# Moving the two layer-norm normalise steps ("center" and "finish") from the Vector engine to GpSimd, with a reordered closing plan

A Trainium2 kernel in raw Bass, reviewed for correctness before it was run.

## The reference

~~~python
import numpy as np
import jax
import jax.numpy as jnp
def _softmax(x, axis=-1):
    return jax.nn.softmax(x, axis=axis)
def _gelu(x):
    return jax.nn.gelu(x, approximate=True)
def _silu(x):
    return jax.nn.silu(x)
def _sigmoid(x):
    return jax.nn.sigmoid(x)
def _layernorm(x, axis=-1, eps=1e-05):
    m = jnp.mean(x, axis=axis, keepdims=True)
    v = jnp.var(x, axis=axis, keepdims=True)
    return (x - m) / jnp.sqrt(v + eps)
def _scatter_add(tgt, idx, src, axis=0):
    return tgt.at[idx].add(src)
def _segment_sum(src, seg, n):
    return jax.ops.segment_sum(src, seg, n)
kernel_name = 'mk_prb_d1_jaxref_r4_20470c'
def setup_inputs(seed: int=0):
    np.random.seed(seed)
    _w = jnp.asarray
    def _L0_attn_setup():
        import math
        import jax, jax.numpy as jnp
        import numpy as np
        N_HEADS = 16
        NUM_BUCKETS = 32
        MAX_DISTANCE = 128
        ROTARY_BASE = 10000.0
        def rotate_half(x):
            x1, x2 = jnp.split(x, 2, axis=-1)
            return jnp.concatenate((-x2, x1), axis=-1)
        def rotary_freqs(T, dim):
            inv_freq = 1.0 / ROTARY_BASE ** (jnp.arange(0, dim, 2, dtype=jnp.float32) / dim)
            t = jnp.arange(T, dtype=jnp.float32)
            freqs = jnp.einsum('i,j->ij', t, inv_freq)
            return jnp.concatenate((freqs, freqs), axis=-1)
        def rel_pos_bucket_causal(rel_pos, num_buckets=NUM_BUCKETS, max_distance=MAX_DISTANCE):
            n = jnp.maximum(-rel_pos, 0)
            max_exact = num_buckets // 2
            is_small = n < max_exact
            n_safe = jnp.maximum(n, 1).astype(jnp.float32)
            val_if_large = max_exact + (jnp.log(n_safe / max_exact) / math.log(max_distance / max_exact) * (num_buckets - max_exact)).astype(jnp.int32)
            val_if_large = jnp.minimum(val_if_large, num_buckets - 1)
            return jnp.where(is_small, n, val_if_large)
        key = jax.random.key(seed)
        ks = jax.random.split(key, 10)
        B, T, C = (2, 512, 256)
        s = 0.02
        return {'x': jax.random.normal(ks[0], (B, T, C), dtype=jnp.float32), 'Wq': jax.random.normal(ks[1], (C, C), dtype=jnp.float32) * s, 'bq': jnp.zeros((C,), dtype=jnp.float32), 'Wk': jax.random.normal(ks[2], (C, C), dtype=jnp.float32) * s, 'bk': jnp.zeros((C,), dtype=jnp.float32), 'Wv': jax.random.normal(ks[3], (C, C), dtype=jnp.float32) * s, 'bv': jnp.zeros((C,), dtype=jnp.float32), 'Wp': jax.random.normal(ks[4], (C, C), dtype=jnp.float32) * s, 'bp': jnp.zeros((C,), dtype=jnp.float32), 'rel_bias_table': jax.random.normal(ks[5], (NUM_BUCKETS, N_HEADS), dtype=jnp.float32) * s}
    _L0_attn_in = _L0_attn_setup()
    def _L0_ffn_setup():
        import jax, jax.numpy as jnp
        import numpy as np
        NUM_COLUMNS = 16
        INPUT_DIM = 256
        NUM_NEURONS = 64
        SPARSITY = 0.05
        B, S = (4, 512)
        def _l2norm(v, axis=-1, eps=1e-12):
            n = jnp.sqrt(jnp.sum(v * v, axis=axis, keepdims=True))
            return v / jnp.maximum(n, eps)
        key = jax.random.key(seed)
        ks = jax.random.split(key, 12)
        D, C, N = (INPUT_DIM, NUM_COLUMNS, NUM_NEURONS)
        inp = {'x': jax.random.normal(ks[0], (B, S, D), dtype=jnp.float32), 'col_emb': jax.random.normal(ks[1], (C, D), dtype=jnp.float32) * 0.02, 'gate_w1': jax.random.normal(ks[2], (D, D // 2), dtype=jnp.float32) / np.sqrt(D), 'gate_b1': jnp.zeros((D // 2,), dtype=jnp.float32), 'gate_w2': jax.random.normal(ks[3], (D // 2, C), dtype=jnp.float32) / np.sqrt(D // 2), 'gate_b2': jnp.zeros((C,), dtype=jnp.float32), 'W_cols': jax.random.normal(ks[4], (C, D, N), dtype=jnp.float32) / np.sqrt(D), 'b_cols': jnp.zeros((C, N), dtype=jnp.float32), 'proj_w': jax.random.normal(ks[5], (C * N, D), dtype=jnp.float32) / np.sqrt(C * N), 'proj_b': jnp.zeros((D,), dtype=jnp.float32), 'ln_g': jnp.ones((D,), dtype=jnp.float32), 'ln_b': jnp.zeros((D,), dtype=jnp.float32)}
        return inp
    _L0_ffn_in = _L0_ffn_setup()
    _d = {'L0_attn_x': _L0_attn_in['x'], 'L0_attn_Wq': _L0_attn_in['Wq'], 'L0_attn_bq': _L0_attn_in['bq'], 'L0_attn_Wk': _L0_attn_in['Wk'], 'L0_attn_bk': _L0_attn_in['bk'], 'L0_attn_Wv': _L0_attn_in['Wv'], 'L0_attn_bv': _L0_attn_in['bv'], 'L0_attn_Wp': _L0_attn_in['Wp'], 'L0_attn_bp': _L0_attn_in['bp'], 'L0_attn_rel_bias_table': _L0_attn_in['rel_bias_table'], 'L0_ffn_col_emb': _L0_ffn_in['col_emb'], 'L0_ffn_gate_w1': _L0_ffn_in['gate_w1'], 'L0_ffn_gate_b1': _L0_ffn_in['gate_b1'], 'L0_ffn_gate_w2': _L0_ffn_in['gate_w2'], 'L0_ffn_gate_b2': _L0_ffn_in['gate_b2'], 'L0_ffn_W_cols': _L0_ffn_in['W_cols'], 'L0_ffn_b_cols': _L0_ffn_in['b_cols'], 'L0_ffn_proj_w': _L0_ffn_in['proj_w'], 'L0_ffn_proj_b': _L0_ffn_in['proj_b'], 'L0_ffn_ln_g': _L0_ffn_in['ln_g'], 'L0_ffn_ln_b': _L0_ffn_in['ln_b']}
    _x0 = _d['L0_attn_x']
    _d['L0_attn_x'] = jax.random.normal(jax.random.fold_in(jax.random.key(seed), 1), (8, 1024, 256), dtype=_x0.dtype)
    del _x0
    return _d
def reference(L0_attn_x, L0_attn_Wq, L0_attn_bq, L0_attn_Wk, L0_attn_bk, L0_attn_Wv, L0_attn_bv, L0_attn_Wp, L0_attn_bp, L0_attn_rel_bias_table, L0_ffn_col_emb, L0_ffn_gate_w1, L0_ffn_gate_b1, L0_ffn_gate_w2, L0_ffn_gate_b2, L0_ffn_W_cols, L0_ffn_b_cols, L0_ffn_proj_w, L0_ffn_proj_b, L0_ffn_ln_g, L0_ffn_ln_b):
    def _L0_attn_ref(x, Wq, bq, Wk, bk, Wv, bv, Wp, bp, rel_bias_table):
        import math
        import jax, jax.numpy as jnp
        import numpy as np
        N_HEADS = 16
        NUM_BUCKETS = 32
        MAX_DISTANCE = 128
        ROTARY_BASE = 10000.0
        def rotate_half(x):
            x1, x2 = jnp.split(x, 2, axis=-1)
            return jnp.concatenate((-x2, x1), axis=-1)
        def rotary_freqs(T, dim):
            inv_freq = 1.0 / ROTARY_BASE ** (jnp.arange(0, dim, 2, dtype=jnp.float32) / dim)
            t = jnp.arange(T, dtype=jnp.float32)
            freqs = jnp.einsum('i,j->ij', t, inv_freq)
            return jnp.concatenate((freqs, freqs), axis=-1)
        def rel_pos_bucket_causal(rel_pos, num_buckets=NUM_BUCKETS, max_distance=MAX_DISTANCE):
            n = jnp.maximum(-rel_pos, 0)
            max_exact = num_buckets // 2
            is_small = n < max_exact
            n_safe = jnp.maximum(n, 1).astype(jnp.float32)
            val_if_large = max_exact + (jnp.log(n_safe / max_exact) / math.log(max_distance / max_exact) * (num_buckets - max_exact)).astype(jnp.int32)
            val_if_large = jnp.minimum(val_if_large, num_buckets - 1)
            return jnp.where(is_small, n, val_if_large)
        B, T, C = x.shape
        H = N_HEADS
        D = C // H
        def heads(y):
            return y.reshape(B, T, H, D).transpose(0, 2, 1, 3)
        q = heads(x @ Wq + bq)
        k = heads(x @ Wk + bk)
        v = heads(x @ Wv + bv)
        freqs = rotary_freqs(T, D)
        cos, sin = (jnp.cos(freqs), jnp.sin(freqs))
        q = q * cos + rotate_half(q) * sin
        k = k * cos + rotate_half(k) * sin
        pos = jnp.arange(T)
        rel_pos = pos[None, :] - pos[:, None]
        bucket = rel_pos_bucket_causal(rel_pos)
        bias = rel_bias_table[bucket]
        bias = bias.transpose(2, 0, 1)
        att = jnp.einsum('bhid,bhjd->bhij', q, k) + bias[None]
        att = att * (1.0 / math.sqrt(D))
        causal = pos[None, :] <= pos[:, None]
        att = jnp.where(causal[None, None], att, -jnp.inf)
        att = jax.nn.softmax(att, axis=-1)
        y = jnp.einsum('bhij,bhjd->bhid', att, v)
        y = y.transpose(0, 2, 1, 3).reshape(B, T, C)
        return y @ Wp + bp
    def _L0_ffn_ref(x, col_emb, gate_w1, gate_b1, gate_w2, gate_b2, W_cols, b_cols, proj_w, proj_b, ln_g, ln_b):
        import jax, jax.numpy as jnp
        import numpy as np
        NUM_COLUMNS = 16
        INPUT_DIM = 256
        NUM_NEURONS = 64
        SPARSITY = 0.05
        B, S = (4, 512)
        def _l2norm(v, axis=-1, eps=1e-12):
            n = jnp.sqrt(jnp.sum(v * v, axis=axis, keepdims=True))
            return v / jnp.maximum(n, eps)
        Bq, Sq, D = x.shape
        C = col_emb.shape[0]
        similarity = jnp.einsum('bsd,cd->bsc', _l2norm(x), _l2norm(col_emb))
        h = jax.nn.gelu(x @ gate_w1 + gate_b1, approximate=False)
        gate_values = jax.nn.sigmoid(h @ gate_w2 + gate_b2)
        logits = similarity + gate_values
        k = max(1, int(C * SPARSITY))
        _, top_idx = jax.lax.top_k(logits, k)
        mask = jnp.sum(jax.nn.one_hot(top_idx, C, dtype=logits.dtype), axis=-2)
        weights = mask * jax.nn.softmax(logits, axis=-1)
        cols = jax.nn.gelu(jnp.einsum('bsd,cdn->bscn', x, W_cols) + b_cols, approximate=False)
        cols = cols * weights[..., None]
        combined = cols.reshape(Bq, Sq, -1)
        y = combined @ proj_w + proj_b + x
        mu = jnp.mean(y, axis=-1, keepdims=True)
        var = jnp.mean((y - mu) ** 2, axis=-1, keepdims=True)
        out = (y - mu) * jax.lax.rsqrt(var + 1e-05) * ln_g + ln_b
        return out
    x = L0_attn_x
    xn = _layernorm(x, axis=-1)
    x = x + _L0_attn_ref(xn, L0_attn_Wq, L0_attn_bq, L0_attn_Wk, L0_attn_bk, L0_attn_Wv, L0_attn_bv, L0_attn_Wp, L0_attn_bp, L0_attn_rel_bias_table) + _L0_ffn_ref(xn, L0_ffn_col_emb, L0_ffn_gate_w1, L0_ffn_gate_b1, L0_ffn_gate_w2, L0_ffn_gate_b2, L0_ffn_W_cols, L0_ffn_b_cols, L0_ffn_proj_w, L0_ffn_proj_b, L0_ffn_ln_g, L0_ffn_ln_b)
    return x
_drawn_inputs = setup_inputs
def setup_inputs(seed=0):
    import zlib
    import numpy as np
    out = dict(_drawn_inputs(seed))
    spreads = {'L0_attn_bq': (0.0, 0.8),
     'L0_attn_bk': (0.0, 0.8),
     'L0_attn_bv': (0.0, 0.503),
     'L0_attn_bp': (0.0, 0.1),
     'L0_ffn_gate_b1': (0.0, 0.8),
     'L0_ffn_gate_b2': (0.0, 0.8),
     'L0_ffn_b_cols': (0.0, 2.0),
     'L0_ffn_proj_b': (0.0, 0.354),
     'L0_ffn_ln_g': (1.0, 0.2),
     'L0_ffn_ln_b': (0.0, 0.1)}
    factors = {'L0_attn_Wq': 8.0,
     'L0_attn_Wk': 8.0,
     'L0_attn_Wv': 8.0,
     'L0_attn_Wp': 3.412,
     'L0_attn_rel_bias_table': 55.95,
     'L0_ffn_col_emb': 8.0,
     'L0_ffn_gate_w1': 8.0,
     'L0_ffn_gate_w2': 8.0,
     'L0_ffn_W_cols': 8.0,
     'L0_ffn_proj_w': 8.0}
    for name, (base, spread) in spreads.items():
        noise = np.random.default_rng([zlib.crc32(name.encode()), seed]).standard_normal(out[name].shape)
        drawn = base * np.exp(spread * noise) if base else spread * noise
        out[name] = jnp.asarray(drawn.astype(out[name].dtype))
    for name, factor in factors.items():
        out[name] = (out[name] * factor).astype(out[name].dtype)
    return out
~~~

## The kernel before

This version passed the check below.

Parts that the change does not touch are left out, as marked.

~~~python
from contextlib import ExitStack
import numpy as np
import concourse.bass as bass
from concourse import mybir
from concourse.alu_op_type import AluOpType as ALU
F32 = mybir.dt.float32
BF16 = mybir.dt.bfloat16
ACT = mybir.ActivationFunctionType
AX = mybir.AxisListType
P = 128
B, T, C = 8, 1024, 256
H, D = 16, 16
GH = 4
NG = H // GH
NT = T // P
CT = 2
CH = CT * P
NC = T // CH
KC = C // P
E = 16
N = 64
EM = E * N // P
BUCKETS = 32
LOWEST = -3.0e38
OFF = -1.0e30
STACK = 6 * D
Q_PARTS = (0, 0, 0, 1, 1, 2)
K_PARTS = (0, 1, 2, 0, 1, 0)
LEAD = NG + 1
HALF = 512
EXTRA = E
QKV = 3 * C + EXTRA
STEPS = [
# ... lines 34 to 37 left out
NS = len(STEPS)
SLOTS = NS * GH
BIASED = [0, 1, 2, 6, 7, 8, 9]
LAST_STEP = (2, NS - 1)
RING = 3
PROBS = 4
SETUP = 4
ROW_TILES = [
# ... lines 46 to 53 left out
EARLY, LATE = range(3), range(3, len(ROW_TILES))
ALL_ROWS = [(h, k) for ks in (EARLY, LATE) for h in range(GH) for k in ks]
FIRST_LATE = (0, LATE[0])
MIDDLE, LAST = (3, 5, 6), (4, 7, 8, 9)
FIRST_ROWS = [(h, k) for ks in (EARLY, MIDDLE, LAST) for h in range(GH) for k in ks]
FIRST_MIDDLE, FIRST_LAST = (0, MIDDLE[0]), (0, LAST[0])
SHEARED = 32
PV_AFTER = 8
SPREAD = 4
SHEAR = 3 * P
N_OFF = 512
CHOSEN_STEPS = 8
NORM_STEPS = 5
M_PIECE = 2
C_PIECES = CT * EM // M_PIECE
N_PIECES = 2
BESIDE = {1: [('columns', 3)],
          2: [('widen', None), ('columns', 4)],
          3: [('keep_rest', None)],
          4: [('columns', 5), ('choice', None)],
          5: [('columns', 6)],
          6: [('columns', 7)],
          7: [('x_turn', None)],
          9: [('y2_stats', None)],
          8: [('mask_turn', None), ('ffn_in', None)],
          10: [('skip', None), ('rest_in', None)],
          11: [('qk_begun', 0), ('qk', 0)],
          12: [('load_q', None), ('v', 0)],
          15: [('qk_begun', 1)],
          16: [('qk', 1)],
          17: [('hidden', None)],
          19: [('v', 1)],
          21: [('gate', None), ('o_turn', 0)],
          23: [('cast', 0)],
          25: [('left', 0), ('middle', 0)],
          26: [('y_turn', 0)],
          28: [('load_k', None), ('project_begun', 0)],
          29: [('project', 0)],
          30: [('cast', 1)],
          31: [('left', 1)],
          32: [('y_turn', 1)],
          34: [('middle', 1)],
          35: [('project_begun', 1)],
          37: [('project', 1)]}
OPENING = [("columns", 0), ("columns", 1), ("columns", 2)]
NEURONS = [("neurons", (k, m)) for k in range(EM // N_PIECES) for m in range(N_PIECES)]
FIRST = ["stats", "center", "x_turn", "qk_begun 0", "qk 0", "qk_begun 1", "qk 1", "turn 1", "v 0", "v 1",
         "hidden", "gate"]
BETWEEN = ["next center", "cast 0", "left 0", "choose", "cast 1", "left 1", "next x_turn", "middle 0", "later stats", "tie",
           "middle 1", "next qk_begun 0", "next qk 0", "choice", "next qk_begun 1", "next qk 1", "next v 0",
           "next turn 1", "next v 1", "next hidden", "mask_turn", "next gate"]
CLOSING = [("load", None), ("load_v", None), ("neurons", (0, 0)), ("neurons", (0, 1)), ("pv", NS - 1), ("o_out", 1),
           ("neurons", (1, 0)), ("neurons", (1, 1)), ("neurons", (2, 0)), ("shift", None),
           ("stats", None), ("choose", None), ("neurons", (2, 1)), ("neurons", (3, 0)), ("finish", None),
           ("neurons", (3, 1)), ("tie", None), ("o_turn", 1), ("shift_turn", None), ("center", None)]
FRONT = {"x_turn", "qk_begun", "qk", "v", "hidden", "gate", "choose", "tie", "cast", "left", "middle"}
FRONT_AHEAD = {"stats", "center"}
FRONT_BEHIND = {"choice", "mask_turn"}
FFN = {"ffn_in", "skip", "neurons"}
FFN_LATER = {"columns", "y2_stats", "finish", "rest_in"}
BANKED = {"x_turn", "qk", "v", "gate", "mask_turn", "o_turn", "shift_turn",
          "columns", "y_turn", "project"}
PE_TIME = {"score": 2, "pv": 9, "columns": 9, "neurons": 10, "x_turn": 4, "qk": 9, "v": 9, "qk_begun": 9,
           "project_begun": 9, "hidden": 9, "mask_turn": 2, "o_turn": 4, "y_turn": 4,
           "project": 9}
DVE_TIME = {"score": 2, "center": 7, "qk": 7, "v": 5, "gate": 1, "choose": 3, "tie": 4, "choice": 3,
            "y2_stats": 10, "mask_turn": 3, "left": 6, "o_turn": 6, "project": 6, "finish": 7, "stats": 10}
def with_rows(plan, first, last, rows):
    spare, most = [], 0
    for at, (stage, arg) in enumerate(plan):
        if first <= at < last:
            dve = 8 if (stage, arg) == ("columns", C_PIECES - 1) else DVE_TIME.get(stage, 0)
            most += PE_TIME.get(stage, 0) - dve + (SPREAD if stage == "score" else 0)
        spare.append(most)
    whole, placed, out = max(spare[first:last]), 0, []
    for at, p in enumerate(plan):
        if at == first:
            out += [("row", row) for row in rows[:2]]
            placed = 2
        if at == last:
            out += [("row", row) for row in rows[placed:]]
            placed = len(rows)
        out.append(p)
        while first <= at < last and placed < len(rows) * spare[at] // whole:
            out.append(("row", rows[placed]))
            placed += 1
    return out
NEEDS = {"qk_begun": "x_turn", "qk": "x_turn", "v": "x_turn", "hidden": "x_turn",
         "project_begun": "y_turn", "project": "y_turn",
         "y_turn": "o_turn", "y2_stats": "columns"}
class Order:
    def __init__(self):
        self.stages, self.banks, self.rings, self.used = [], 0, 0, {}
    def add(self, stage, g, arg=None):
        needs = self.used.get(NEEDS.get(stage))
        if stage == "turn":
            needs = self.used["qk", arg]
        if stage == "gate":
            needs = self.used["hidden"]
        if stage == "pv":
            needs = self.used["score", arg]
        self.stages.append((stage, g, arg, self.banks, self.rings, needs))
        ringed = stage in ("score", "neurons", "hidden")
        self.used[stage] = self.rings if ringed else self.banks
        self.used[stage, arg[0] if stage == "score" else arg] = self.used[stage]
        self.banks += stage in BANKED and not (stage == "columns" and arg < C_PIECES - 1)
        self.rings += ringed and not (stage == "neurons" and arg[1] < N_PIECES - 1)
def iteration(batch):
    o = Order()
    for g in range(NG):
# ... lines 164 to 169 left out
        for i in range(SLOTS):
            s, h = divmod(i, GH)
            plan.append(("score", (s, h)))
            if i >= PV_AFTER and (i - PV_AFTER) % GH == 0:
                done = (i - PV_AFTER) // GH
# ... lines 175 to 242 left out
def layer_kernel(nc, a, out):
    ctx = ExitStack()
    with ctx:
        def sb(name, shape, dt=F32):
            return ctx.enter_context(nc.sbuf_tensor(name, shape, dt))
        def pb(name, shape, dt=F32):
            return ctx.enter_context(nc.psum_tensor(name, shape, dt))
        def sem(name):
            return ctx.enter_context(nc.semaphore(name))
        kept_d = nc.dram_tensor("kept_d", (B, NC, P, 2, CT * C), F32, kind="Internal").ap()
        parts_d = nc.dram_tensor("parts_d", (B, 3, 2 * KC, P, T), BF16, kind="Internal").ap()
        v_d = nc.dram_tensor("v_d", (B, P, NT, C), F32, kind="Internal").ap()
        rest_d = nc.dram_tensor("rest_d", (B, P, NT, C), F32, kind="Internal").ap()
        offsets_d = nc.dram_tensor("offsets_d", (2, H, N_OFF), F32, kind="Internal").ap()
        turns_d = nc.dram_tensor("turns_d", (NC, P, 2, CH), F32, kind="Internal").ap()
        sheared_d = nc.dram_tensor("sheared_d", (2, H, SHEARED, SHEAR), F32, kind="Internal").ap()
# ... lines 259 to 290 left out
        ffn_t = again[:, 1, :].rearrange("p (k n) -> p k n", n=CH)
        def normed(g):
            return (skip, ffn_t) if g == -LEAD else (xn, xn_t)
        rest = sb("rest", [P, CT, C])
# ... lines 295 to 425 left out
        def chunk_of(b, g):
# ... lines 427 to 430 left out
            return fb, c, fb * NC + c
        def ffn_of(b, g, ahead):
            m = g + ahead
            if isinstance(b, int) and b < 0:
# ... lines 435 to 440 left out
        def loaded_group(b, g):
            tb, tg = (0, g + 2) if g < 0 else (b, g + 2) if g + 2 < NG else (b + 1, g + 2 - NG)
            return tb, tg, tb * NG + tg
        def wait(eng, s, value):
            if not isinstance(value, int) or value > 0:
                eng.wait_ge(s, value)
# ... lines 447 to 468 left out
        def _(sp):
# ... lines 470 to 473 left out
            def load_x(fb, c):
                wait(sp, xn_ready, fb * NC + c - 1)
                alone(sp)
                sp.dma_start(x[:, c % 2], x_v[fb, c]).then_inc(x_in[c % 2], 16)
# ... lines 478 to 542 left out
            def body(stages, b, bank_n, ring_n):
                for stage, g, arg, banks, rings, needs in stages:
# ... lines 545 to 588 left out
                    elif stage == "load_v":
                        tb, tg, ti = loaded_group(b, g)
                        sp.wait_ge(v_out, (tb + 1) * (NC * 16))
                        alone(sp)
                        wait(sp, v_aug_ready, ti)
                        alone(sp)
                        sp.dma_start(v_in[:, :, :], v_d[tb, :, :, tg * GH * D:(tg + 1) * GH * D]) \
# ... lines 596 to 600 left out
                    elif stage == "x_turn":
                        if g > -LEAD:
                            sp.wait_ge(bank_drained[i], use + 2)
                            alone(sp)
                            sp.dma_start(kept_d[fb, c], kept[:, :, :]).then_inc(kept_out, 16)
                        if not isinstance(n, int) or n + 2 < B * NC:
                            load_x(*((fb, c + 2) if c + 2 < NC else (fb + 1, c + 2 - NC)))
# ... lines 608 to 620 left out
                    elif stage == "ffn_in":
                        mb, mc, m = ffn_of(b, g, 2)
                        sp.wait_ge(kept_out, m * 16)
                        alone(sp)
                        wait(sp, moments2_ready, m)
                        alone(sp)
                        sp.dma_start(again[:, :, :], kept_d[mb, mc]).then_inc(kept_in, 16)
                    elif stage == "rest_in":
                        mb, mc, m = ffn_of(b, g, 1)
                        wait(sp, rest_out, m * 16)
                        alone(sp)
                        sp.dma_start(rest[:, :, :], x_v[mb, mc]).then_inc(x_again, 16)
                    elif stage == "keep_rest":
                        mb, mc, m = ffn_of(b, g, 0)
                        sp.wait_ge(rest_all, m + 1)
                        alone(sp)
                        sp.dma_start(rest_d[mb, :, mc * CT:(mc + 1) * CT, :], rest[:, :, :]).then_inc(rest_out, 16)
                    elif stage == "shift_turn":
                        sp.wait_ge(bank_drained[i], use + 2)
# ... lines 640 to 666 left out
            sp.wait_ge(rest_out, B * NC * 16)
            sp.wait_ge(kept_out, (B * NC - 1) * 16)
        @block.gpsimd
        def _(pool):
            fills = [(y2[BUCKETS:BUCKETS + 1, 0, 0:H], LOWEST), (power[:, :], -0.5), (maxima[:, :, :], LOWEST)]
            fills += [(stack_k[i][STACK:STACK + 3], 1.0) for i in range(2)]
            assert len(fills) == FILLS
            for k, (dst, value) in enumerate(fills):
                wait(pool, filled, k)
                pool.memset(dst, value).then_inc(filled, 1)
            pool.wait_ge(filled, FILLS)
            pool.wait_ge(qk_weights_in, QK_LOADS * 16)
            sort_weights(pool, 0)
            pool.wait_ge(sorted_ready[0], KC)
            pool.wait_ge(embedded, 1)
            pool.tensor_scalar(norm[0:E, 1, 0:1], norm[0:E, 0, 0:1], 1e-24, None, ALU.max).then_inc(embedded, 1)
            pool.wait_ge(embedded, 2)
            pool.tensor_tensor(norm[0:E, 2, 0:1], norm[0:E, 1, 0:1], power[0:E, 0:1], ALU.pow) \
                .then_inc(embedded, 1)
            pool.wait_ge(embedded, 4)
            def body(stages, b, bank_n, ring_n):
                for stage, g, arg, banks, rings, needs in stages:
                    fb, c, n = chunk_of(b, g)
                    i, use = bank_use(bank_n, banks)
                    bank = bank_pair[i]
                    tile_n = ring_n[0] + rings
                    ab, ag, gi = next_group(b, g)
                    if stage == "stats":
                        wait(pool, rstd_ready, n)
                        pool.wait_ge(moments_ready, n + 1)
                        alone(pool)
                        pool.tensor_scalar(norm[:, 0, :], moments[:, :, 1], 1e-5, None, ALU.add) \
                            .then_inc(norm_step, 1)
                        pool.wait_ge(norm_step, n * NORM_STEPS + 1)
                        pool.tensor_tensor(rstd[:, :], norm[:, 0, :], power[:, :], ALU.pow) \
                            .then_inc(rstd_ready, 1)
                    elif stage == "finish":
                        mb, mc, m = ffn_of(b, g, 1)
                        pool.wait_ge(y2n_ready, m + 1)
                        for t in range(CT):
                            ins = pool.tensor_tensor(y2n[:, t, :], y2n[:, t, :], gain[:, :], ALU.mult)
                        ins.then_inc(scaled, 1)
                        pool.wait_ge(scaled, m + 1)
                        pool.wait_ge(rest_ready, m + 1)
                        pool.tensor_tensor(rest[:, :, :], rest[:, :, :], y2n[:, :, :], ALU.add) \
                            .then_inc(rest_all, 1)
                    elif stage == "x_turn":
                        pool.wait_ge(rstd_ready, n + 1)
                        pool.wait_ge(norm_step, n * NORM_STEPS + 1)
                        pool.tensor_tensor(norm[:, 1, :], rstd[:, :], rstd[:, :], ALU.mult).then_inc(norm_step, 1)
                        pool.wait_ge(norm_step, n * NORM_STEPS + 2)
                        pool.tensor_tensor(norm[:, 2, :], norm[:, 1, :], moments[:, :, 1], ALU.mult) \
                            .then_inc(norm_step, 1)
                        pool.wait_ge(norm_step, n * NORM_STEPS + 3)
                        alone(pool)
                        pool.tensor_scalar(norm[:, 3, :], norm[:, 2, :], float(C), 1e-24, ALU.mult, ALU.max) \
                            .then_inc(norm_step, 1)
                        pool.wait_ge(norm_step, n * NORM_STEPS + 4)
                        alone(pool)
                        wait(pool, chosen, n * CHOSEN_STEPS - (CHOSEN_STEPS - 1))
                        pool.tensor_tensor(norm[:, 4, :], norm[:, 3, :], power[:, :], ALU.pow) \
                            .then_inc(norm_step, 1)
                    elif stage == "skip":
                        mb, mc, m = ffn_of(b, g, 2)
                        if g == -2:
                            pool.wait_ge(weights_in, LOADS * 16)
                            pool.tensor_tensor(b_rest[:, :], b_rest[:, :], result[:, 0, 0, :], ALU.add) \
                                .then_inc(rest_bias, 1)
                            pool.wait_ge(rest_bias, 1)
                            pool.wait_ge(xn_ready, 1)
                        wait(pool, kept_in, m * 16)
                        for t in range(CT):
                            ins = pool.tensor_tensor(skip[:, t, :], skip[:, t, :], b_proj[:, :], ALU.add)
                        ins.then_inc(skip_ready, 1)
                    elif stage == "qk":
                        if arg == 1 and n < NC:
                            continue
                        k = ropes(n, arg)
                        pool.wait_ge(bank_drained[i], use + 2)
                        pool.wait_ge(turns_in[n % 2], (n // 2 + 1) * 16)
                        wait(pool, left_ready, n * KC + (arg + 1 - KC))
                        for operands in by_sin(n, arg):
                            ins = pool.tensor_tensor(*operands)
# ... lines 750 to 762 left out
                    elif stage == "middle":
                        t = arg
                        pool.wait_ge(mid_ready, n * CT + (t + 1))
                        wait(pool, parts_out[2], n * 16)
                        pool.tensor_tensor(parts[2][:, KC * t:KC * t + KC, :], qk[:, t],
                                           parts[1][:, KC * t:KC * t + KC, :], ALU.subtract).then_inc(lo_ready, 1)
                    elif stage == "widen":
                        if g == -1:
                            pool.wait_ge(padded, PADS)
                        pool.wait_ge(v_in_done, gi * 16 + 16)
                        wait(pool, probs_used, (gi - 1) * NS + PROBS)
                        alone(pool)
                        pool.tensor_copy(v_aug[ag % 2][:, :, :, 0:D],
                                         v_in[:, :, :].rearrange("p t (h d) -> p t h d", d=D)) \
                            .then_inc(v_aug_ready, 1)
                    elif stage == "y2_stats":
                        mb, mc, m = ffn_of(b, g, 1)
                        wait(pool, rstd2_ready, m)
                        pool.wait_ge(moments2_ready, m + 1)
                        alone(pool)
# ... lines 783 to 785 left out
                        pool.tensor_tensor(rstd2[:, :], norm[:, 5, :], power[:, :], ALU.pow) \
                            .then_inc(rstd2_ready, 1)
            run(pool, body)
        @block.scalar
        def _(act):
# ... lines 791 to 793 left out
            act.sem_inc(o_out, 1)
            act.dma_start(qk[0:BUCKETS + 1, :, :], a["offset_picks"]).then_inc(setup_in, 16)
            act.dma_start(y2[0:BUCKETS, 0, 0:H], a["rel_bias_table"]).then_inc(setup_in, 16)
            act.dma_start(act_t[0:E, 0, :], a["col_emb"]).then_inc(setup_in, 16)
            act.dma_start(ident[:, :], a["ident"]).then_inc(setup_in, 16)
# ... lines 799 to 819 left out
            def body(stages, b, bank_n, ring_n):
                for stage, g, arg, banks, rings, needs in stages:
# ... lines 822 to 844 left out
                    elif stage == "x_turn":
                        act.wait_ge(bank_filled[i], use + 1)
                        wait(act, kept_out, (n - 1) * 16)
                        for t in range(CT):
                            ins = act.activation(normed(g)[1][:, :, t * P:(t + 1) * P],
# ... lines 850 to 865 left out
                    elif stage == "cast":
                        rotated(act, n, arg)
                        wait(act, parts_out[0], n * 16)
                        act.activation(parts[0][:, KC * arg:KC * arg + KC, :], rot[:, arg], ACT.Copy).then_inc(hi_ready, 1)
                    elif stage == "middle":
                        t = arg
                        act.wait_ge(left_ready, n * KC + (t + 1))
                        wait(act, parts_out[1], n * 16)
                        act.activation(parts[1][:, KC * t:KC * t + KC, :], qk[:, t], ACT.Copy).then_inc(mid_ready, 1)
                    elif stage == "mask_turn":
                        act.wait_ge(bank_filled[i], use + 1)
                        act.activation(others_t[:, c, :], bank[0:E, 0:CH], ACT.Copy).then_inc(bank_drained[i], 1)
                    elif stage == "shift_turn":
                        act.wait_ge(bank_filled[i], use + 1)
                        wait(act, shift_in, gi * 48)
                        act.activation(shift_t[:, :], bank[:, :].bitcast(BF16)[0:3 * GH * NT, 0:P], ACT.Copy) \
                            .then_inc(bank_drained[i], 1)
# ... lines 883 to 900 left out
        def _(pe):
# ... lines 902 to 925 left out
            def body(stages, b, bank_n, ring_n):
                for stage, g, arg, banks, rings, needs in stages:
# ... lines 928 to 932 left out
                    G = b * NG + g
# ... lines 934 to 985 left out
                    elif stage == "x_turn":
                        pe.wait_ge(xn_ready, n + 1)
                        for t in range(CT):
                            for k in range(KC):
# ... lines 990 to 1032 left out
                    elif stage == "neurons":
# ... lines 1034 to 1037 left out
                        if arg == (0, 0):
                            wait(pe, kept_in, m_at * 16)
                        if m == 0:
                            pe.wait_ge(ring_drained, tile_n + 1)
# ... lines 1042 to 1079 left out
        def _(dve):
# ... lines 1081 to 1096 left out
            dve.wait_ge(embedded, 3)
            dve.tensor_scalar(y2n[0:E, 1, :], emb, norm[0:E, 2, 0:1], None, ALU.mult).then_inc(embedded, 1)
            dve.wait_ge(filled, FILLS)
            dve.wait_ge(bank_filled[0], SETUP)
# ... lines 1101 to 1103 left out
            def body(stages, b, bank_n, ring_n):
                for stage, g, arg, banks, rings, needs in stages:
# ... lines 1106 to 1126 left out
                    elif stage == "row":
# ... lines 1128 to 1133 left out
                        if at == 0:
                            wait(dve, shift_step, gi * 6)
                            alone(dve)
                        dve.wait_ge(rows_filled, i + 1)
# ... lines 1138 to 1152 left out
                    elif stage == "shift":
# ... lines 1154 to 1159 left out
                        step(2)
                        dve.tensor_tensor(shift_l[:, 0, :], shift[:, :], shift_p[:, 0, :], ALU.subtract) \
                            .then_inc(shift_step, 1)
                        step(3)
                        dve.tensor_copy(shift_p[:, 1, :], shift_l[:, 0, :]).then_inc(shift_step, 1)
                        step(4)
                        dve.tensor_tensor(shift_l[:, 1, :], shift_l[:, 0, :], shift_p[:, 1, :], ALU.subtract) \
                            .then_inc(shift_step, 1)
                        step(5)
                        dve.tensor_copy(shift_p[:, 2, :], shift_l[:, 1, :]).then_inc(shift_step, 1)
                    elif stage == "o_turn":
                        k = b * (2 * NG) + (2 * g + arg)
                        o4 = bank[:, :].rearrange("p (i h e) -> p i h e", h=GH, e=32)
                        dve.wait_ge(bank_filled[i], use + 1)
                        dve.reciprocal(inv[:, :, :], o4[:, :, :, D]).then_inc(inv_ready, 1)
                        dve.wait_ge(inv_ready, k + 2)
                        dst = y[:, arg * 4:(arg + 1) * 4, g * GH * D:(g + 1) * GH * D]
                        dve.tensor_tensor(dst.rearrange("p i (h d) -> p i h d", d=D), o4[:, :, :, 0:D],
                                          inv[:, :, :].rearrange("p i (h o) -> p i h o", o=1)
                                          .to_broadcast((P, 4, GH, D)), ALU.mult).then_inc(bank_drained[i], 1)
                    elif stage == "stats":
                        dve.wait_ge(x_in[c % 2], (fb * (NC // 2) + (c // 2 + 1)) * 16)
                        for t in range(CT):
                            ins = dve.bn_stats(stats[:, t, :], x[:, c % 2, t, :])
                        ins.then_inc(stats_done, 1)
                        dve.wait_ge(stats_done, n + 1)
                        alone(dve)
                        wait(dve, norm_step, n * NORM_STEPS - 2)
                        alone(dve)
                        for t in range(CT):
                            ins = dve.bn_aggr(moments[:, t, :], stats[:, t, :])
                        ins.then_inc(moments_ready, 1)
                    elif stage == "center":
                        dve.wait_ge(rstd_ready, n + 1)
                        wait(dve, kept_out, (n - 1) * 16)
                        for t in range(CT):
                            ins = dve.tensor_scalar(normed(g)[0][:, t, :], x[:, c % 2, t, :], moments[:, t, 0:1],
                                                    rstd[:, t:t + 1], ALU.subtract, ALU.mult)
                        ins.then_inc(xn_ready, 1)
                    elif stage == "qk":
                        dve.wait_ge(bank_filled[i], use + 1)
                        if g == -LEAD:
                            dve.wait_ge(qk_weights_in, QK_LOADS * 16)
                        wait(dve, lo_ready, n * KC + (arg + 1 - KC))
                        for s in range(KC):
                            ins = dve.tensor_scalar(qk[:, arg, s, :], bank[:, s * CH:(s + 1) * CH],
                                                    b_qk[:, arg * KC + s:arg * KC + s + 1], None, ALU.add)
                        ins.then_inc(bank_drained[i], 1)
                    elif stage == "turn":
                        i, use = bank_use(bank_n, needs)
                        dve.wait_ge(bank_drained[i], use + 2)
                        dve.wait_ge(turns_in[n % 2], (n // 2 + 1) * 16)
                        wait(dve, left_ready, n * KC)
                        for operands in by_sin(n, 1):
                            ins = dve.tensor_tensor(*operands)
                        ins.then_inc(turn_step, 1)
                        dve.wait_ge(turn_step, n * 3 + 1)
                        dve.tensor_tensor(*by_cos(n, 1)).then_inc(turn_step, 1)
                        dve.wait_ge(turn_step, n * 3 + 2)
                        for operands in added(1):
                            ins = dve.tensor_tensor(*operands)
                        ins.then_inc(turn_step, 1)
                    elif stage == "v":
                        dve.wait_ge(bank_filled[i], use + 1)
                        if g == -LEAD and arg == 0:
                            dve.wait_ge(weights_in, LOADS * 16)
                        wait(dve, v_out, n * 16)
                        dve.tensor_tensor(v[:, arg, :], bank[:, 0:C], b_v[:, :], ALU.add) \
                            .then_inc(v_ready, 1)
                        dve.wait_ge(norm_step, n * NORM_STEPS + 5)
                        dve.tensor_scalar(like[:, arg, :], bank[:, C:C + E], norm[:, 4, arg:arg + 1], 0.5,
                                          ALU.mult, ALU.add).then_inc(bank_drained[i], 1)
                    elif stage == "gate":
                        dve.wait_ge(bank_filled[i], use + 1)
                        dve.tensor_tensor(gate_in[:, :, :], bank[:, 0:CT * E].rearrange("p (t e) -> p t e", e=E),
                                          b_gate[:, :].rearrange("p (o e) -> p o e", o=1)
                                          .to_broadcast((P, CT, E)), ALU.add).then_inc(bank_drained[i], 1)
                    elif stage == "choose":
                        step = lambda k: dve.wait_ge(chosen, n * CHOSEN_STEPS + k)
                        dve.wait_ge(tanh_ready, n + 1)
                        dve.scalar_tensor_tensor(out=logits[:, :, :], in0=gate_th[:, :, :], scalar=0.5,
                                                 in1=like[:, :, :], op0=ALU.mult, op1=ALU.add).then_inc(chosen, 1)
                        step(1)
                        dve.tensor_reduce(top[:, :], logits[:, :, :], AX.X, ALU.max).then_inc(chosen, 1)
                    elif stage == "tie":
                        step = lambda k: dve.wait_ge(chosen, n * CHOSEN_STEPS + k)
                        step(2)
                        dve.tensor_tensor(tied[:, :, :], logits[:, :, :], each(top[:, :]), ALU.is_equal) \
                            .then_inc(chosen, 1)
                        dve.tensor_tensor(below[:, :, :], logits[:, :, :], each(top[:, :]), ALU.subtract) \
                            .then_inc(chosen, 1)
                        step(3)
                        dve.tensor_tensor(ranked[:, :, :], tied[:, :, :],
                                          rank[:, :].rearrange("p (o e) -> p o e", o=1).to_broadcast((P, CT, E)),
                                          ALU.mult).then_inc(chosen, 1)
                    elif stage == "choice":
                        step = lambda k: dve.wait_ge(chosen, n * CHOSEN_STEPS + k)
                        step(5)
                        dve.tensor_reduce(first[:, :], ranked[:, :, :], AX.X, ALU.max).then_inc(chosen, 1)
                        step(6)
                        dve.tensor_tensor(others[:, :, :], ranked[:, :, :], each(first[:, :]), ALU.not_equal) \
                            .then_inc(chosen, 1)
                    elif stage == "mask_turn":
                        dve.wait_ge(share_ready, n + 1)
                        dve.tensor_reduce(total[:, :], shares[:, :, :], AX.X, ALU.add).then_inc(chosen, 1)
                        dve.wait_ge(chosen, n * CHOSEN_STEPS + 8)
                        dve.reciprocal(weight[:, c, :], total[:, :]).then_inc(weight_ready, 1)
                    elif stage == "left":
                        dve.wait_ge(hi_ready, n * KC + (arg + 1))
                        dve.tensor_tensor(qk[:, arg], rot[:, arg], parts[0][:, KC * arg:KC * arg + KC, :], ALU.subtract) \
                            .then_inc(left_ready, 1)
                    elif stage == "columns" and arg == C_PIECES - 1:
                        dve.wait_ge(bank_filled[i], use + 1)
                        mb, mc, m = ffn_of(b, g, 1)
                        dve.wait_ge(weight_ready, m + 1)
                        dve.wait_ge(skip_ready, m + 1)
                        for t in range(CT):
                            ins = dve.scalar_tensor_tensor(out=y2[:, t, :], in0=bank[:, t * C:(t + 1) * C],
                                                           scalar=weight[:, mc, t:t + 1], in1=skip[:, t, :],
                                                           op0=ALU.mult, op1=ALU.add)
                        ins.then_inc(bank_drained[i], 1)
                    elif stage == "y2_stats":
                        i, use = bank_use(bank_n, needs)
                        dve.wait_ge(bank_drained[i], use + 2)
                        for t in range(CT):
                            ins = dve.bn_stats(stats2[:, t, :], y2[:, t, :])
                        ins.then_inc(stats2_done, 1)
                        dve.wait_ge(stats2_done, ffn_of(b, g, 1)[2] + 1)
                        alone(dve)
                        for t in range(CT):
                            ins = dve.bn_aggr(moments2[:, t, :], stats2[:, t, :])
                        ins.then_inc(moments2_ready, 1)
                    elif stage == "finish":
                        mb, mc, m = ffn_of(b, g, 1)
                        dve.wait_ge(rstd2_ready, m + 1)
                        wait(dve, rest_all, m)
                        for t in range(CT):
                            ins = dve.tensor_scalar(y2n[:, t, :], y2[:, t, :], moments2[:, t, 0:1],
                                                    rstd2[:, t:t + 1], ALU.subtract, ALU.mult)
                        ins.then_inc(y2n_ready, 1)
                    elif stage == "project":
                        dve.wait_ge(bank_filled[i], use + 1)
                        dve.wait_ge(rest_in_done[arg % 2], projected(b, g) * (NC // 2 * 16) + (arg // 2 + 1) * 16)
                        sum_ = result[:, arg % 2].rearrange("p t n -> p (t n)")
                        dve.tensor_tensor(sum_, bank[:, :], sum_, ALU.add) \
                            .then_inc(bank_drained[i], 1)
            run(dve, body)
SETUP_LOADS = 6
QK_LOADS = 6
LOADS = 11
LATE_LOADS = KC + 3
NEAR_LOADS = 3 * P // SHEARED
FILLS = 5
PADS = 4
_INS = {
    "x": "L0_attn_x", "Wq": "L0_attn_Wq", "bq": "L0_attn_bq", "Wk": "L0_attn_Wk", "bk": "L0_attn_bk",
    "Wv": "L0_attn_Wv", "bv": "L0_attn_bv", "Wp": "L0_attn_Wp", "bp": "L0_attn_bp",
    "rel_bias_table": "L0_attn_rel_bias_table", "col_emb": "L0_ffn_col_emb", "gate_w1": "L0_ffn_gate_w1",
    "gate_b1": "L0_ffn_gate_b1", "gate_w2": "L0_ffn_gate_w2", "gate_b2": "L0_ffn_gate_b2",
    "W_cols": "L0_ffn_W_cols", "b_cols": "L0_ffn_b_cols", "proj_w": "L0_ffn_proj_w",
    "proj_b": "L0_ffn_proj_b", "ln_g": "L0_ffn_ln_g", "ln_b": "L0_ffn_ln_b",
}
def shape_constants():
    f = np.float32
    freq = f(1.0) / f(10000.0) ** (np.arange(0, D, 2, dtype=f) / f(D))
    angle = np.arange(T, dtype=f)[:, None] * freq.astype(f)[None, :]
    cos, sin = np.cos(angle).astype(f), np.sin(angle).astype(f)
    rotary = np.stack([cos, sin, -sin], axis=1).reshape(NT, P, 3, D // 2).transpose(1, 0, 2, 3)
# ... lines 1328 to 1339 left out
    return {
# ... lines 1341 to 1343 left out
        "offset_picks": np.ascontiguousarray(np.stack([picks, picks[:, ::-1]], axis=1)),
        "pick": np.where(np.arange(E)[:, None] == neuron[None, :], f(OFF), f(0)).astype(f),
    }
def kernel(**inputs):
# ... lines 1348 to 1352 left out
    for name, arr in list(given.items()) + list(shape_constants().items()):
        arrays[f"in_{name}_dram"] = arr
        args[name] = nc.dram_tensor(f"in_{name}_dram", arr.shape, mybir.dt.from_np(arr.dtype),
                                    kind="ExternalInput").ap()
    out = nc.dram_tensor("out_0_dram", (B, T, C), F32, kind="ExternalOutput").ap()
# ... lines 1358 to 1361 left out
~~~

## The change

The change takes load off the Vector engine by running both normalise passes, `(x - mean) * rstd` for the input norm and for the FFN norm, on GpSimd, which already computes `rstd` and `rstd2`. The instructions, waits and increments move over unchanged. "center" is placed directly after "stats" in `CLOSING`, so the normalised chunk is ready earlier. `DVE_TIME` loses the two entries.

~~~diff
--- before.py
+++ after.py
@@ -103,10 +103,10 @@
            "middle 1", "next qk_begun 0", "next qk 0", "choice", "next qk_begun 1", "next qk 1", "next v 0",
            "next turn 1", "next v 1", "next hidden", "mask_turn", "next gate"]
 CLOSING = [("load", None), ("load_v", None), ("neurons", (0, 0)), ("neurons", (0, 1)), ("pv", NS - 1), ("o_out", 1),
            ("neurons", (1, 0)), ("neurons", (1, 1)), ("neurons", (2, 0)), ("shift", None),
-           ("stats", None), ("choose", None), ("neurons", (2, 1)), ("neurons", (3, 0)), ("finish", None),
-           ("neurons", (3, 1)), ("tie", None), ("o_turn", 1), ("shift_turn", None), ("center", None)]
+           ("stats", None), ("center", None), ("choose", None), ("neurons", (2, 1)), ("neurons", (3, 0)), ("finish", None),
+           ("neurons", (3, 1)), ("tie", None), ("o_turn", 1), ("shift_turn", None)]
 FRONT = {"x_turn", "qk_begun", "qk", "v", "hidden", "gate", "choose", "tie", "cast", "left", "middle"}
 FRONT_AHEAD = {"stats", "center"}
 FRONT_BEHIND = {"choice", "mask_turn"}
 FFN = {"ffn_in", "skip", "neurons"}
@@ -115,10 +115,10 @@
           "columns", "y_turn", "project"}
 PE_TIME = {"score": 2, "pv": 9, "columns": 9, "neurons": 10, "x_turn": 4, "qk": 9, "v": 9, "qk_begun": 9,
            "project_begun": 9, "hidden": 9, "mask_turn": 2, "o_turn": 4, "y_turn": 4,
            "project": 9}
-DVE_TIME = {"score": 2, "center": 7, "qk": 7, "v": 5, "gate": 1, "choose": 3, "tie": 4, "choice": 3,
-            "y2_stats": 10, "mask_turn": 3, "left": 6, "o_turn": 6, "project": 6, "finish": 7, "stats": 10}
+DVE_TIME = {"score": 2, "qk": 7, "v": 5, "gate": 1, "choose": 3, "tie": 4, "choice": 3,
+            "y2_stats": 10, "mask_turn": 3, "left": 6, "o_turn": 6, "project": 6, "stats": 10}
 def with_rows(plan, first, last, rows):
     spare, most = [], 0
     for at, (stage, arg) in enumerate(plan):
         if first <= at < last:
@@ -699,10 +699,23 @@
                             .then_inc(norm_step, 1)
                         pool.wait_ge(norm_step, n * NORM_STEPS + 1)
                         pool.tensor_tensor(rstd[:, :], norm[:, 0, :], power[:, :], ALU.pow) \
                             .then_inc(rstd_ready, 1)
+                    elif stage == "center":
+                        pool.wait_ge(rstd_ready, n + 1)
+                        wait(pool, kept_out, (n - 1) * 16)
+                        for t in range(CT):
+                            ins = pool.tensor_scalar(normed(g)[0][:, t, :], x[:, c % 2, t, :], moments[:, t, 0:1],
+                                                     rstd[:, t:t + 1], ALU.subtract, ALU.mult)
+                        ins.then_inc(xn_ready, 1)
                     elif stage == "finish":
                         mb, mc, m = ffn_of(b, g, 1)
+                        pool.wait_ge(rstd2_ready, m + 1)
+                        wait(pool, rest_all, m)
+                        for t in range(CT):
+                            ins = pool.tensor_scalar(y2n[:, t, :], y2[:, t, :], moments2[:, t, 0:1],
+                                                     rstd2[:, t:t + 1], ALU.subtract, ALU.mult)
+                        ins.then_inc(y2n_ready, 1)
                         pool.wait_ge(y2n_ready, m + 1)
                         for t in range(CT):
                             ins = pool.tensor_tensor(y2n[:, t, :], y2n[:, t, :], gain[:, :], ALU.mult)
                         ins.then_inc(scaled, 1)
@@ -1188,15 +1201,8 @@
                         alone(dve)
                         for t in range(CT):
                             ins = dve.bn_aggr(moments[:, t, :], stats[:, t, :])
                         ins.then_inc(moments_ready, 1)
-                    elif stage == "center":
-                        dve.wait_ge(rstd_ready, n + 1)
-                        wait(dve, kept_out, (n - 1) * 16)
-                        for t in range(CT):
-                            ins = dve.tensor_scalar(normed(g)[0][:, t, :], x[:, c % 2, t, :], moments[:, t, 0:1],
-                                                    rstd[:, t:t + 1], ALU.subtract, ALU.mult)
-                        ins.then_inc(xn_ready, 1)
                     elif stage == "qk":
                         dve.wait_ge(bank_filled[i], use + 1)
                         if g == -LEAD:
                             dve.wait_ge(qk_weights_in, QK_LOADS * 16)
@@ -1288,16 +1294,8 @@
                         alone(dve)
                         for t in range(CT):
                             ins = dve.bn_aggr(moments2[:, t, :], stats2[:, t, :])
                         ins.then_inc(moments2_ready, 1)
-                    elif stage == "finish":
-                        mb, mc, m = ffn_of(b, g, 1)
-                        dve.wait_ge(rstd2_ready, m + 1)
-                        wait(dve, rest_all, m)
-                        for t in range(CT):
-                            ins = dve.tensor_scalar(y2n[:, t, :], y2[:, t, :], moments2[:, t, 0:1],
-                                                    rstd2[:, t:t + 1], ALU.subtract, ALU.mult)
-                        ins.then_inc(y2n_ready, 1)
                     elif stage == "project":
                         dve.wait_ge(bank_filled[i], use + 1)
                         dve.wait_ge(rest_in_done[arg % 2], projected(b, g) * (NC // 2 * 16) + (arg // 2 + 1) * 16)
                         sum_ = result[:, arg % 2].rearrange("p t n -> p (t n)")
~~~

## The check

The check is the build for the chip, then a run in the instruction-level simulator with its race detector on. The run must end, and the outputs must be finite and agree with the reference within bounds. The ways it can end:

A. it passes
B. a data race: two accesses to the same memory (SBUF, PSUM or DRAM) that nothing orders, a PSUM bank conflict among them
C. a semaphore race: a wait that different increments can meet, or an increment or clear that is not ordered with a wait and can change what the wait sees
D. deadlock or hang: instructions wait on each other for ever, whether the build finds the cycle, the simulator stops, or the run times out
E. NaN or inf turns up in an output or on the way
F. wrong values: finite, but they differ from the reference by more than the check allows
G. a read of memory that was never written or still holds another tile's data, or an access out of bounds
H. the build refuses the kernel: no space, an operand or instruction that the hardware rules do not allow, or a check of the builder such as low-precision accumulation
I. the chip stops the program with an error

## The review, before the run

The engines run separate instruction streams, and only semaphores order them (the Trainium skill, "Trainium Architecture — The Big Picture"). Each buffer that "center" and "finish" read or write therefore needs an edge.

**center**
- `x`: GpSimd reads it after `rstd_ready`, which follows `moments_ready`, which follows the Vector wait on `x_in`. The reload waits on `xn_ready, fb * NC + c - 1`, so center n-2 has finished. Safe.
- `moments`: Vector `bn_aggr` for chunk n waits on `norm_step, n * NORM_STEPS - 2`, which is 5(n-1)+3. GpSimd raises that in x_turn n-1, after center n-1. Safe.
- `rstd`: GpSimd is now both writer and reader, with a wait on `rstd_ready, n + 1`. Safe.
- `xn`: `kept_out, (n - 1) * 16` covers the store of chunk n-1. That store was issued after the transposes drained. Chunk 0 goes to `skip`, and the later in-place add waits on `xn_ready, 1`. Safe.
- Plan order: center now sits earlier, but everything it waits for (stats n, x_turn n-1) is still earlier in the list. No cycle.

**finish**
- `y2n`: GpSimd writes it, scales it and adds it to `rest`, with `y2n_ready`, `scaled` and `rest_all` between. The setup use of `y2n` by Vector is covered by `embedded, 4` and, for the tensor engine's read, through `bank_filled[0], SETUP`. Safe.
- Reads of `y2` and `moments2` after their writes: `rstd2_ready, m + 1` follows `moments2_ready`. Safe.
- `rstd2`: GpSimd only. Safe.

**Reuse of `y2`.** Vector writes `y2` in the last "columns" piece. Before the change, finish(m) preceded columns(m+1) in Vector program order. Now the reader is on GpSimd. The Vector writer waits only on `bank_filled[i]`, `weight_ready, m + 1` and `skip_ready, m + 1`.

With real numbers:
- At g = -1, y2_stats(0) comes before skip(1), and skip(1) before finish(0).
- At g = 0, columns(1) ends at slot 6 and overwrites `y2`. Its wait is `skip_ready` ≥ 2.
- skip(1) already met that wait at g = -1, before finish(0) in the GpSimd stream. The wait says nothing about finish(0).
- `weight_ready` is raised by Vector itself.

For `bank_filled`, a path would have to leave GpSimd after finish(0) and reach the tensor engine or Vector by slot 6:
- `rest_all` is seen only by SP at "keep_rest" (slot 3) and by GpSimd itself. No visible SP transfer after that feeds Vector before slot 6.
- "widen" at slot 2 prepares the next group's values, so no product in this group waits for it.
- `xn_ready` is raised by center, and its reader x_turn is at slot 7 anyway.

No visible path exists.

**Reuse of `moments2`.** finish(m) reads `moments2[:, t, 0:1]` on GpSimd, and `bn_aggr` in y2_stats(m+1) rewrites it at slot 9. That stage waits only on Vector's own `bank_drained` and `stats2_done`. The deleted Vector wait on `rstd2_ready` gave no replacement. GpSimd's own y2_stats read is still covered through skip(m+1), but the finish read is not.

**Other points**
- Counts: `xn_ready` and `y2n_ready` still rise once per chunk, now from one different engine.
- Hang: finish waits on its own earlier `rest_all` and on earlier stages only.
- Build: `tensor_scalar` with two fp32 `[P, 1]` scalars on SBUF operands looks legal on GpSimd. Other GpSimd `tensor_scalar` calls in the body use `alone(pool)`, which is a small doubt.
- Numerics: same operations and dtype. Timing probably lets finish end long before the overwrite, so values would likely be right; the missing order is what a race detector would report.

Least trust: `y2` between finish(m) on GpSimd and columns(m+1) on Vector.

A 0.09, B 0.83, C 0.02, D 0.02, E 0.005, F 0.01, G 0.005, H 0.015, I 0.005

Forecast: B

## The result

The version failed with a data race.

~~~text
RaceCondition: Single-core race (core 0)
WRITE(stats) without proper synchronization with prior op READ(stats) which is DVE instruction #13, but this WRITE is only synchronized with DVE instructions through #12.
Prior Instruction I-21631 : DVE BNStatsAggregate out=[dt.float32@moments_set:[[4, 128], [1, 2]]] in=[dt.float32@stats_set:[[12, 128], [1, 6]]] 
Current Instruction I-21634 : DVE BNStats wait:S[x_in1]>=16 out=[dt.float32@stats_set:[[12, 128], [1, 6]]] in=[dt.float32@x_set+512:[[1024, 128], [1, 256]]] 
~~~

## The repair

A later version passed the same check. Against the failing version:

~~~diff
--- before.py
+++ after.py
@@ -1186,24 +1186,27 @@
                         dve.wait_ge(bank_filled[i], use + 1)
                         dve.reciprocal(inv[:, :, :], o4[:, :, :, D]).then_inc(inv_ready, 1)
                         dve.wait_ge(inv_ready, k + 2)
                         dst = y[:, arg * 4:(arg + 1) * 4, g * GH * D:(g + 1) * GH * D]
                         dve.tensor_tensor(dst.rearrange("p i (h d) -> p i h d", d=D), o4[:, :, :, 0:D],
                                           inv[:, :, :].rearrange("p i (h o) -> p i h o", o=1)
                                           .to_broadcast((P, 4, GH, D)), ALU.mult).then_inc(bank_drained[i], 1)
                     elif stage == "stats":
                         dve.wait_ge(x_in[c % 2], (fb * (NC // 2) + (c // 2 + 1)) * 16)
+                        wait(dve, moments_ready, n)
                         for t in range(CT):
                             ins = dve.bn_stats(stats[:, t, :], x[:, c % 2, t, :])
                         ins.then_inc(stats_done, 1)
                         dve.wait_ge(stats_done, n + 1)
                         alone(dve)
                         wait(dve, norm_step, n * NORM_STEPS - 2)
+                        alone(dve)
+                        wait(dve, xn_ready, n)
                         alone(dve)
                         for t in range(CT):
                             ins = dve.bn_aggr(moments[:, t, :], stats[:, t, :])
                         ins.then_inc(moments_ready, 1)
                     elif stage == "qk":
                         dve.wait_ge(bank_filled[i], use + 1)
                         if g == -LEAD:
                             dve.wait_ge(qk_weights_in, QK_LOADS * 16)
                         wait(dve, lo_ready, n * KC + (arg + 1 - KC))
@@ -1273,26 +1276,28 @@
                     elif stage == "left":
                         dve.wait_ge(hi_ready, n * KC + (arg + 1))
                         dve.tensor_tensor(qk[:, arg], rot[:, arg], parts[0][:, KC * arg:KC * arg + KC, :], ALU.subtract) \
                             .then_inc(left_ready, 1)
                     elif stage == "columns" and arg == C_PIECES - 1:
                         dve.wait_ge(bank_filled[i], use + 1)
                         mb, mc, m = ffn_of(b, g, 1)
                         dve.wait_ge(weight_ready, m + 1)
                         dve.wait_ge(skip_ready, m + 1)
+                        wait(dve, y2n_ready, m)
                         for t in range(CT):
                             ins = dve.scalar_tensor_tensor(out=y2[:, t, :], in0=bank[:, t * C:(t + 1) * C],
                                                            scalar=weight[:, mc, t:t + 1], in1=skip[:, t, :],
                                                            op0=ALU.mult, op1=ALU.add)
                         ins.then_inc(bank_drained[i], 1)
                     elif stage == "y2_stats":
                         i, use = bank_use(bank_n, needs)
                         dve.wait_ge(bank_drained[i], use + 2)
+                        wait(dve, moments2_ready, ffn_of(b, g, 1)[2])
                         for t in range(CT):
                             ins = dve.bn_stats(stats2[:, t, :], y2[:, t, :])
                         ins.then_inc(stats2_done, 1)
                         dve.wait_ge(stats2_done, ffn_of(b, g, 1)[2] + 1)
                         alone(dve)
                         for t in range(CT):
                             ins = dve.bn_aggr(moments2[:, t, :], stats2[:, t, :])
                         ins.then_inc(moments2_ready, 1)
                     elif stage == "project":
~~~

## Which parts matter

Each of these was run through the same check:

- the repair without its part at lines 1201 to 1201 (from `alone(dve)`) of the failing version: passed the check
- the repair without its part at lines 1290 to 1290 (from `for t in range(CT):`) of the failing version: passed the check
- only the part of the repair at lines 1195 to 1195 (from `for t in range(CT):`) of the failing version: failed with a data race ("RaceCondition: Single-core race (core 0) / WRITE(y2) without proper synchronization with prior op READ(y2) which is Pool instruction #107, but this WRITE is only synchronized with Pool instructions through #104. / Prior Instruction I-3013 :  PL TensorScalarPtr wait:S[rstd2_ready]>=1 out=[dt.float32@y2n_set:[[512, 128], [1, 256]]] in=[dt.float32@y2_set:[[512, 128], [1, 256]], dt.float32@moments2_set:[[4, 128], [1, 1]], dt.float32@rstd2_set:[[2, 128], [1, 1]]] op0=AluOpType.subtract reverse0=False op1=AluOpType.mult reverse1=False apply_transpose=False is_")
- the repair without its part at lines 1282 to 1282 (from `for t in range(CT):`) of the failing version: failed with a data race ("RaceCondition: Single-core race (core 0) / WRITE(y2) without proper synchronization with prior op READ(y2) which is Pool instruction #107, but this WRITE is only synchronized with Pool instructions through #104. / Prior Instruction I-3013 :  PL TensorScalarPtr wait:S[rstd2_ready]>=1 out=[dt.float32@y2n_set:[[512, 128], [1, 256]]] in=[dt.float32@y2_set:[[512, 128], [1, 256]], dt.float32@moments2_set:[[4, 128], [1, 1]], dt.float32@rstd2_set:[[2, 128], [1, 1]]] op0=AluOpType.subtract reverse0=False op1=AluOpType.mult reverse1=False apply_transpose=False is_")
- only the part of the repair at lines 1201 to 1201 (from `alone(dve)`) of the failing version: failed with a data race, as before
- only the part of the repair at lines 1282 to 1282 (from `for t in range(CT):`) of the failing version: failed with a data race, as before

## Why

**The fault.** Moving "center" and "finish" to GpSimd also took their waits off Vector. Two of those waits had a second job: they told Vector that its own earlier instructions had finished.

**The reported race.**
- The current instruction waits `S[x_in1]>=16`. The wait in "stats" is `(fb * (NC // 2) + (c // 2 + 1)) * 16` on `x_in[c % 2]`, with NC = 4. The value 16 on the odd semaphore means fb = 0, c = 1, so n = 1.
- The offset `x_set+512` is x half 1, t = 0. The write therefore goes to `stats[:, 0, :]`, the first `bn_stats` of chunk 1.
- The prior instruction is the t = 0 `bn_aggr` of chunk 0, which reads those same six values.

Before the change, Vector ran center(0) between the two. Its `dve.wait_ge(rstd_ready, n + 1)` could pass only after GpSimd had seen `moments_ready` ≥ 1, which the last `bn_aggr` of chunk 0 raises.

Afterwards Vector's latest proof about itself is `dve.wait_ge(stats_done, n + 1)`. That covers `bn_stats` but not the `bn_aggr` after it, which fits "only synchronized with DVE instructions through #12". The `x_in` wait adds nothing, because the load of chunk 1 waits for `xn_ready` ≥ 0, which is no wait.

**The second race.** With only `wait(dve, moments_ready, n)` added, the check fails on `y2`. The reader waits `S[rstd2_ready]>=1`, so m = 0: GpSimd's finish(0) reads `y2`. The message's current instruction is not printed. The Vector code that writes `y2` in the loop is the last "columns" piece, whose waits (`bank_filled`, `weight_ready`, `skip_ready`) say nothing about finish(0).

**The repair, by the runs.**
- `wait(dve, moments_ready, n)` in "stats" removes the reported race. Each single-part run without it fails as before. It makes Vector wait for its previous `bn_aggr` to complete.
- `wait(dve, y2n_ready, m)` in "columns" is needed too. Without it the `y2` race appears. It holds the overwrite until finish(m-1) has read `y2`.
- `wait(dve, xn_ready, n)` is not needed; the check passes without it. The existing `norm_step` wait is met in x_turn n-1, after center n-1 in the GpSimd stream.
- `wait(dve, moments2_ready, ...)` is not needed beside the "columns" wait. `y2n_ready` ≥ m already follows `rstd2_ready` ≥ m, hence `moments2_ready` ≥ m. By the same order, finish(m-1) has read `moments2` before it is rewritten.

The two needed waits add real ordering edges, so they cure the fault and do not merely quiet the checker.

**Not settled.** Dropping both redundant parts together was not run. No run reports a race on `moments2` or `stats2`. Whether later chunks also raced on `stats` is not shown; in steady state other waits may cover it.

## On a chip

The `y2` race could do harm: engines run unsynchronised streams and the Trainium skill ("Trainium Architecture — The Big Picture") calls unsynced concurrent access to the same memory a real hazard, so a late finish could normalise the next chunk's `y2`. For the reported `stats` race, a write behind a read on one in-order engine, nothing shown establishes harm; the skill's "VectorE: DVE Perf Modes" measures stale data for same-engine read-after-write, not for this direction.

## The review in hindsight

The forecast B was right, and the `y2` pair the review worked out, finish(0) on GpSimd against the Vector writer, is a real race: a run with only the "stats" wait reports it. It was not the first to be reported, and the review missed the one on `stats`.

The step that let it slip is the opening rule: "Each buffer that "center" and "finish" read or write therefore needs an edge". This assumed that the moved waits served only the buffers of the moved stages. `stats` is touched by neither stage, so it was never listed.

The code gave reason to ask. With `dve.wait_ge(rstd_ready, n + 1)` deleted, no wait in "stats" ahead of its `bn_stats` proves that the previous chunk's `bn_aggr` has finished: `stats_done` is raised before that `bn_aggr`, and the `norm_step` wait stands after the `bn_stats`. Whether a wait of another stage comes between depends on plan lines that are left out. The review noted the loss of the `rstd2_ready` wait, but only for `moments2`, and did not ask the same of the `rstd_ready` wait.

It closed `moments` through `norm_step`. The run without the repair's `xn_ready` wait passed, which agrees.

## What to carry to other kernels

When a stage moves to another engine, list the waits that leave the old engine, and for each ask which of that engine's own earlier instructions it proved complete. Buffers that the moved stage never touches can depend on it, as `stats` did here. Then check that every later overwrite on the old engine is ordered, by its own wait or through another, after the new reader, as `y2` needed, and expect a checker that stops at the first race to hide the next one.
